# A change to a kernel

A Trainium2 kernel in raw Bass. Each change is traced through the code before it is run; then its result is given, and at the end why.

## The inputs

From the reference program:

~~~python
kernel_name = 'mk_metaformer_d1_conv_nhwc128_5a493d'
~~~

The reference program's inputs, by name, type and shape:

~~~text
x: float32 [1, 384, 384, 128]
L0_conv_mask: float32 [1, 384, 384]
L0_conv_norm_w: float32 [128]
L0_conv_norm_b: float32 [128]
L0_conv_W_left: float32 [128, 128]
L0_conv_W_right: float32 [128, 128]
L0_conv_W_left_gate: float32 [128, 128]
L0_conv_W_right_gate: float32 [128, 128]
L0_conv_W_out_gate: float32 [128, 128]
L0_conv_out_norm_w: float32 [128]
L0_conv_out_norm_b: float32 [128]
L0_conv_W_out: float32 [128, 128]
L0_ffn_gate_w: float32 [64, 128]
L0_ffn_gate_b: float32 [64]
L0_ffn_weight1: float32 [64, 129, 512]
L0_ffn_weight2: float32 [64, 513, 128]
~~~

## The kernel

This version passes the check below. Parts that the changes do not touch are left out, as marked.

~~~python
import concourse.bass as bass
from concourse import mybir
from contextlib import ExitStack
def metaformer_layer_kernel(
    nc: bass.Bass,
    x: bass.AP,
    mask: bass.AP,
    norm_w: bass.AP,
    norm_b: bass.AP,
    W_left: bass.AP,
    W_right: bass.AP,
    W_left_gate: bass.AP,
    W_right_gate: bass.AP,
    W_out_gate: bass.AP,
    out_norm_w: bass.AP,
    out_norm_b: bass.AP,
    W_out: bass.AP,
    gate_w: bass.AP,
    gate_b: bass.AP,
    weight1: bass.AP,
    weight2: bass.AP,
    out: bass.AP,
):
# ... lines 24 to 27 left out
    ALU = mybir.AluOpType
    ACT = mybir.ActivationFunctionType
    AX = mybir.AxisListType
    ds = bass.ds
    P = 128
    N = x.shape[1]
    D = x.shape[3]
    E = gate_w.shape[0]
    HF = weight1.shape[2]
    K = 8
    S = N * N
    NBLK = N // P
    TB = 8
    TU = TB // 2
    RB = N // TB
    NB = NBLK * RB
    CB = P // TB
    NCH = NB // CB
    EPS_C = 1e-6
    EPS = 1e-5
    HC = HF // P
    XG = 8
    EG = E // 2
# ... lines 51 to 55 left out
    with ctx:
        def sb(name, shape, dt):
            return ctx.enter_context(nc.sbuf_tensor(name, shape, dt))
        def pb(name, shape, dt):
            return ctx.enter_context(nc.psum_tensor(name, shape, dt))
        def sem(name):
            return ctx.enter_context(nc.semaphore(name))
        sides = nc.dram_tensor("sides", (2, NBLK, NBLK, P, D * P), bf16, kind="Internal").ap()
        arena = sb("arena", [P, 4 * D * P], bf16)
        stage = arena[:, :].rearrange("k (c s d i) -> k c s d i", c=2, s=2, d=D)
        right_res = arena[:, 0:2 * D * P].rearrange("k (t d j) -> k t d j", t=2, d=D)
        tri = arena[:, 2 * D * P:4 * D * P].rearrange("j (c i d) -> j c i d", c=2, i=P)
# ... lines 68 to 74 left out
        def piece(*shape):
            n = 1
            for v in shape:
                n *= v
            flat = work[:, at[0]:at[0] + n]
            at[0] += n
            names = "abc"[:len(shape)]
            return flat.rearrange(f"p ({' '.join(names)}) -> p {' '.join(names)}",
                                  **{k: v for k, v in zip(names, shape)})
        tout = piece(2, TB, D)
        xin = piece(2, TB, D)
        xh, xnt, on, gated, tt = (piece(2, TU * D) for _ in range(5))
# ... lines 87 to 103 left out
        bst = sb("bst", [P, 2 * TB, 6], fp32)
        tmp = sb("tmp", [P, 3, 2 * TB], fp32)
        sm = sb("sm", [P, 2, 2, TB], fp32)
        xst = sb("xst", [P, 2, 2, TB], fp32)
        sm2 = sb("sm2", [P, 2, 2 * TB], fp32)
# ... lines 109 to 116 left out
        def carve(shape, dt=fp32):
            n = 1
            for v in shape:
                n *= v
            at = used[0]
            used[0] += n
            flat = work[:, at:at + n]
            if dt != fp32:
                flat = flat.bitcast(dt)
            if len(shape) == 2:
                return flat.rearrange("p (a b) -> p a b", a=shape[0])
            return flat
# ... lines 129 to 148 left out
        V_PICKED, V_VAR, V_U, V_PT, V_OE, V_NEW = 16, 83, 84, 89, 96, 97
# ... lines 150 to 188 left out
        b_triout = sem("b_triout")
        b_bn = sem("b_bn")
        b_s1 = sem("b_s1")
        b_s2 = sem("b_s2")
        b_sm = sem("b_sm")
        b_arg = sem("b_arg")
        b_ost = sem("b_ost")
        b_ost1 = sem("b_ost1")
        b_on = sem("b_on")
        b_on1 = sem("b_on1")
        b_otp = sem("b_otp")
        b_onw = sem("b_onw")
        b_gated = sem("b_gated")
        b_y = sem("b_y")
        b_t = sem("b_t")
        b_rst = sem("b_rst")
# ... lines 205 to 238 left out
        def live(n):
            return not isinstance(n, int) or 0 <= n < NB
        def await_(eng, s, v):
            if not isinstance(v, int) or v > 0:
                eng.wait_ge(s, v)
        def pass_on(eng, s):
            eng.sem_inc(s, 1)
        def rows_of(b):
            return ds((b % RB) * TB, TB)
        def cols_of(b):
            return ds((b // RB) * P, P)
        block = ctx.enter_context(nc.Block())
        @block.sync
        def _(sp):
# ... lines 253 to 261 left out
            def load_x(b, slot):
                await_(sp, a_xh, 2 * (b - 4) + 2)
                sp.dma_start(x_slots[slot], x3[rows_of(b), cols_of(b), :].rearrange("i j d -> j i d")
                             ).then_inc(a_x[slot], 16)
            def load_xs(lo, hi):
                with sp.Fori(lo // 4, hi // 4) as q:
                    for slot in range(4):
                        load_x(4 * q + slot, slot)
# ... lines 270 to 272 left out
            def store_side(c, side, quarter, stored):
                n = D * P // 4
                sp.dma_start(sides[ds(side, 1), c // NBLK, c % NBLK, :, quarter * n:(quarter + 1) * n
                                   ].rearrange("s k n -> k (s n)"),
                             stage[:, (c + 1) % 2, ds(side, 1), quarter * D // 4:(quarter + 1) * D // 4, :
                                   ].rearrange("k s d i -> k (s d i)")).then_inc(stored, 16)
# ... lines 279 to 298 left out
            for quarter in range(4):
                store_side(NCH - 1, 1, quarter, a_last[1])
            def load_lr(eb, par, resident):
                c = eb // CB
                jb, ib = c // NBLK, c % NBLK
                at = (eb % CB) * TB * P
                await_(sp, b_tri, 2 * (eb - 2) + 2)
                sp.dma_start(lr[:, par, 0:3, :, :].rearrange("k q d i -> k q (d i)"),
                             sides[0, :, ds(ib, 1), :, ds(at, TB * P)].rearrange("t o k n -> k (t o) n")
                             ).then_inc(b_lr[par], 16)
                sp.dma_start(lr[:, par, 3, :, :].rearrange("k d i -> k (d i)"),
                             sides[1, 2, ds(jb, 1), :, ds(at, TB * P)].rearrange("o k n -> k (o n)")
                             ).then_inc(b_lr[par], 16)
                if resident:
                    sp.dma_start(right_res[:, :, ds((eb % CB) * TB, TB), :].rearrange("k t d j -> k t (d j)"),
                                 sides[1, 0:2, ds(jb, 1), :, ds(at, TB * P)].rearrange("t o k n -> k (t o) n")
                                 ).then_inc(b_res[par], 16)
            def load_x2(b, par):
                await_(sp, b_xh, 2 * (b - 2) + 2)
                pass_on(sp, s_sp)
                for h in range(2):
                    await_(sp, b_t, 2 * (b - 2) + h + 1)
                    pass_on(sp, s_sp)
                    sp.dma_start(xin[:, par, h * TU:(h + 1) * TU, :],
                                 x3[ds((b % RB) * TB + h * TU, TU), cols_of(b), :].rearrange("i j d -> j i d")
                                 ).then_inc(b_x[par][h], 16)
            def store_t(b, par):
                sp.wait_ge(b_t, 2 * b + 2)
                sp.dma_start(out3[rows_of(b), cols_of(b), :].rearrange("i j d -> j i d"), tout[:, par, :, :]
                             ).then_inc(b_store[par], 16)
            load_lr(0, 0, False)
            load_lr(1, 1, False)
            for quarter in range(4):
                store_side(NCH - 1, 0, quarter, a_last[0])
            load_x2(0, 0)
            load_x2(1, 1)
            with sp.Fori(1, CB // 2 + 1) as eb_2:
                for par in range(2):
                    load_lr(2 * eb_2 + par, par, False)
            sp.wait_ge(a_last[0], 64)
            sp.wait_ge(a_last[1], 64)
            LA = CB + 2
            for lo, hi, resident in [(0, 30, False), (30, 46, True), (46, 78, False), (78, 94, True),
                                     (94, NB - LA, False)]:
                with sp.Fori(lo // 2, hi // 2) as b_2:
                    b = 2 * b_2
                    for par in range(2):
                        load_lr(b + par + LA, par, resident)
                        load_x2(b + par + 2, par)
                        store_t(b + par, par)
            for b in range(NB - LA, NB - CB):
                load_x2(b + 2, b % 2)
                store_t(b, b % 2)
            def load_layer1(e, slot, s_load):
                sp.dma_start(experts[:, ds(slot, 1), 0, :].rearrange("d e h -> d (e h)"),
                             weight1[ds(e, 1), 0:D, :].rearrange("e d h -> d (e h)")).then_inc(s_load, 16)
            def load_layer2(e, slot, s_load):
                sp.dma_start(experts[:, ds(slot, 1), 1, :].rearrange("p e (c o) -> p (e c) o", c=HC),
                             weight2[ds(e, 1), 0:HF, :].rearrange("e (c h) o -> h (e c) o", c=HC)
                             ).then_inc(s_load, 16)
            sp.wait_ge(b_tri, 2 * NB)
            sp.wait_ge(b_on, NB - CB)
            sp.wait_ge(b_on1, NB - CB)
            def early_experts(q):
                for k in range(3):
                    load_layer1(3 * q + k, 3 * q + k, c_early)
                    load_layer2(3 * q + k, 3 * q + k, c_early)
            with sp.Fori(0, CB // 2 - 1) as q:
                early_experts(q)
                for par in range(2):
                    b = 2 * q + NB - CB + par
                    load_x2(b + 2, par)
                    store_t(b, par)
            early_experts(CB // 2 - 1)
            store_t(NB - 2, 0)
            store_t(NB - 1, 1)
            sp.wait_ge(b_on, NB)
            sp.wait_ge(b_on1, NB)
            with sp.Fori(0, XG) as e:
                load_layer1(3 * XG + e, 3 * XG + e, c_w3)
                load_layer2(3 * XG + e, 3 * XG + e, c_w3)
            sp.wait_ge(b_exp, NB)
            for par in range(2):
                sp.wait_ge(b_store[par], 16 * NB // 2)
# ... lines 383 to 388 left out
            for k in range(4):
                sp.wait_ge(c_l1, k + 1)
                with sp.Fori(0, XG) as e:
                    load_layer1(EG + k * XG + e, k * XG + e, c_w1[k])
            for k in range(4):
                sp.wait_ge(c_l2, k + 1)
                with sp.Fori(0, XG) as e:
                    load_layer2(EG + k * XG + e, k * XG + e, c_w2[k])
            sp.wait_ge(c_scatter, 64)
        @block.gpsimd
        def _(pool):
# ... lines 400 to 404 left out
            def norm_x(b, par, slot):
# ... lines 406 to 408 left out
                nc.gpsimd.tensor_scalar(xst[:, par, 1, :], sm[:, par, 1, :], (1.0 + EPS) / D, EPS * EPS_C,
                                        ALU.mult, ALU.add).then_inc(a_arg, 1)
                nc.gpsimd.tensor_scalar(xst[:, par, 0, :], sm[:, par, 0, :], -0.5, 0.0,
                                        ALU.mult, ALU.add)
# ... lines 413 to 417 left out
                for h in range(2):
                    await_(pool, a_tp, 2 * (b - 1) + h + 1)
                    pass_on(pool, s_pool)
                    for t in range(TU):
                        n = h * TU + t
                        last = nc.gpsimd.tensor_scalar(xh[:, h, t * D:(t + 1) * D], x_slots[slot][:, n, :],
                                                       xst[:, par, 0, n:n + 1], xst[:, par, 1, n:n + 1],
                                                       ALU.add, ALU.mult)
                    last.then_inc(a_xh, 1)
            pool.wait_ge(s_const, 1)
            for b in range(4):
                norm_x(b, b % 2, b)
            with pool.Fori(1, NB // 4) as q:
                for slot in range(4):
                    norm_x(4 * q + slot, slot % 2, slot)
            pool.wait_ge(a_keep, NB)
            def norm_x2(b, par, h):
# ... lines 435 to 438 left out
                if isinstance(b, int) and b == 0:
                    pool.wait_ge(a_tp, 2 * NB - 1 + h)
                else:
                    pool.wait_ge(b_xtp, 2 * (b - 1) + h + 1)
                pass_on(pool, s_pool)
                for t in range(TU):
                    n = h * TU + t
                    last = nc.gpsimd.tensor_scalar(xh[:, h, t * D:(t + 1) * D], xin[:, par, n, :],
                                                   xst[:, par, 0, n:n + 1], xst[:, par, 1, n:n + 1],
                                                   ALU.add, ALU.mult)
                last.then_inc(b_xh, 1)
            def batch_stats(b, par):
                pool.wait_ge(b_sm, b + 2)
                await_(pool, b_lgs, 2 * (b - 2))
                await_(pool, b_on, b)
                await_(pool, b_on1, b)
                pass_on(pool, s_pool)
                nc.gpsimd.tensor_scalar(st2[:, par, 1, :], sm2[:, 1, :], 1.0 / D, EPS, ALU.mult, ALU.add
                                        ).then_inc(b_arg, 1)
                nc.gpsimd.tensor_scalar(ost[:, par, 0, :], sm2[:, 0, TB:2 * TB], -0.5, 0.0, ALU.mult, ALU.add)
                pool.wait_ge(b_arg, b + 2)
                nc.gpsimd.tensor_tensor(tst[:, par, 1, :], tst[:, par, 1, :], mhalf[:, :], ALU.pow
                                        ).then_inc(b_rst, 1)
                nc.gpsimd.tensor_tensor(ost[:, par, 1, :], ost[:, par, 1, :], mhalf[:, :], ALU.pow
                                        ).then_inc(b_ost, 1)
                pool.wait_ge(b_ost, b + 2)
                nc.gpsimd.tensor_tensor(ost[:, par, 2, :], ost[:, par, 0, :], ost[:, par, 1, :], ALU.mult
                                        ).then_inc(b_ost1, 1)
            def step(b, par):
                if live(b + 1):
                    norm_x2(b + 1, 1 - par, 0)
                batch_stats(b, par)
                if live(b + 1):
                    norm_x2(b + 1, 1 - par, 1)
# ... lines 473 to 475 left out
            for b in range(4):
                step(b, b % 2)
            with pool.Fori(2, NB // 2 - 1) as b_2:
                step(2 * b_2, 0)
                step(2 * b_2 + 1, 1)
            for b in range(NB - 2, NB + 1):
                step(b, b % 2)
            pool.wait_ge(b_exp, NB)
            for par in range(2):
# ... lines 485 to 494 left out
            pool.wait_ge(c_v, V_VAR)
            nc.gpsimd.tensor_scalar(rst4[:, :], mv4[:, :, 1], 1.0, EPS, ALU.mult, ALU.add).then_inc(c_pool, 1)
            pool.wait_ge(c_pool, 1)
            nc.gpsimd.tensor_tensor(rst4[:, :], rst4[:, :], mhalf[:, 0:4], ALU.pow).then_inc(c_pool, 1)
# ... lines 499 to 512 left out
        def _(pe):
# ... lines 514 to 528 left out
            def transpose_x(u, h):
                pe.wait_ge(a_xh, u + 1)
                await_(pe, a_xn, u - 1)
                for t in range(TU):
                    last = nc.tensor.transpose(bank[h][:, t * P:(t + 1) * P], xh[:, h, t * D:(t + 1) * D],
                                               ident[:, :])
                last.then_inc(a_tp, 1)
            def project(u, h):
                pe.wait_ge(a_xn, u + 1)
                for t in range(TU):
                    await_(pe, a_side, 4 * (u - 1) + t + 1)
                    nc.tensor.matmul(bank[2 + t][:, :], xnt[:, h, t * P:(t + 1) * P], w_lr,
                                     start=True, stop=True).then_inc(a_lr, 1)
            pe.wait_ge(s_wcopy, 17)
            transpose_x(0, 0)
# ... lines 544 to 557 left out
            bxo = [bx, bo]
            def triangle(eb, par, h, resident):
                if h == 0:
                    pe.wait_ge(b_lr[par], 32 * (eb // 2) + 32)
                    if resident:
                        pe.wait_ge(b_res[par], (eb // (NBLK * CB) - 1) * (16 * CB // 2) + 16 * ((eb % CB) // 2) + 16)
                await_(pe, b_triout, 2 * eb + h)
                for q in range(TU):
                    dd = h * TU + q
                    d = (eb % CB) * TB + dd
                    o = be[:, q * P:(q + 1) * P]
                    for k in range(2):
                        nc.tensor.matmul(o, right_res[:, k, ds(d, 1), :].rearrange("k o j -> k (o j)"),
                                         lr[:, par, k, dd, :], start=(k == 0), stop=False)
                    last = nc.tensor.matmul(o, lr[:, par, 3, dd, :], lr[:, par, 2, dd, :], start=False, stop=True)
                last.then_inc(b_tri, 1)
            def transpose_x2(b, h):
                pe.wait_ge(b_xh, 2 * b + h + 1)
                if h == 0:
                    await_(pe, b_tt, 2 * (b - 1))
                else:
                    await_(pe, b_onw, 2 * b)
                for t in range(TU):
                    last = nc.tensor.transpose(bxo[h][:, t * P:(t + 1) * P], xh[:, h, t * D:(t + 1) * D],
                                               ident[:, :])
                last.then_inc(b_xtp, 1)
            def gate(b, h):
                pe.wait_ge(b_xn, 2 * b + h + 1)
                await_(pe, b_gated, 2 * (b - 1) + h + 1)
                nc.tensor.matmul(bg[h][:, :], w_og[:, :], xnt[:, h, :], start=True, stop=True).then_inc(b_gate, 1)
            def transpose_on(b, h):
                pe.wait_ge(b_on1 if h else b_on, b + 1)
                if h == 0:
                    pe.wait_ge(b_xn, 2 * b + 2)
                else:
                    pe.wait_ge(b_onw, 2 * b + 1)
                for t in range(TU):
                    last = nc.tensor.transpose(bo[:, t * P:(t + 1) * P], on[:, h, t * D:(t + 1) * D], ident[:, :])
                last.then_inc(b_otp, 1)
            def project_out(b, h):
                pe.wait_ge(b_gated, 2 * b + h + 1)
                await_(pe, b_t, 2 * b + h)
                for t in range(TU):
                    last = nc.tensor.matmul(by[:, t * D:(t + 1) * D], gated[:, h, t * P:(t + 1) * P], w_o[:, :],
                                            start=True, stop=True)
                last.then_inc(b_y, 1)
            def transpose_t(b, par, h):
                pe.wait_ge(b_t, 2 * b + h + 1)
                if h == 0:
                    pe.wait_ge(b_xn, 2 * NB if isinstance(b, int) and b == NB - 1 else 2 * b + 3)
                else:
                    pe.wait_ge(b_tt, 2 * b + 1)
                for t in range(TU):
                    last = nc.tensor.transpose(bx[:, t * P:(t + 1) * P], tout[:, par, h * TU + t, :], ident[:, :])
                last.then_inc(b_ttp, 1)
            def logits(b, h):
                pe.wait_ge(b_tt, 2 * b + h + 1)
                await_(pe, b_lgs, 2 * b + h)
                for t in range(TU):
                    at = (h * TU + t) * E
                    last = nc.tensor.matmul(bl[:, at:at + E], tt[:, h, t * P:(t + 1) * P], g_c[:, :],
                                            start=True, stop=True)
                last.then_inc(b_logit, 1)
            def transpose_logits(b):
                pe.wait_ge(b_lgs, 2 * b + 2)
                await_(pe, b_exp, b)
                for h in range(2):
                    for q in range(2):
                        at = (2 * h + q) * P
                        last = nc.tensor.transpose(blt[:, at:at + P], lgs[:, h, 2 * q * E:(2 * q + 2) * E],
                                                   ident[:, :])
                last.then_inc(b_ltp, 1)
            def step(b, par, tri=False, resident=False):
                if tri:
                    triangle(b + CB, par, 0, resident)
                if live(b):
                    transpose_x2(b, 1)
                if live(b - 2):
                    transpose_logits(b - 2)
                if live(b):
                    gate(b, 0)
                if live(b - 1):
                    transpose_t(b - 1, 1 - par, 0)
                if live(b):
                    transpose_on(b, 0)
                if tri:
                    triangle(b + CB, par, 1, resident)
                if live(b):
                    gate(b, 1)
                if live(b - 1):
                    transpose_t(b - 1, 1 - par, 1)
                if live(b):
                    transpose_on(b, 1)
                if live(b - 1):
                    logits(b - 1, 0)
                if live(b):
                    project_out(b, 0)
                if live(b - 1):
                    logits(b - 1, 1)
                if live(b + 1):
                    transpose_x2(b + 1, 0)
                if live(b):
                    project_out(b, 1)
            pe.wait_ge(a_side, 8 * NB)
            pe.wait_ge(b_resfirst, 64)
            for eb in range(2):
                for h in range(2):
                    triangle(eb, eb, h, False)
            with pe.Fori(1, CB // 2) as eb_2:
                for par in range(2):
                    for h in range(2):
                        triangle(2 * eb_2 + par, par, h, False)
            transpose_x2(0, 0)
            for b in range(4):
                step(b, b % 2, True)
            for lo, hi, tri_on, resident in [(4, 32, True, False), (32, 48, True, True), (48, 80, True, False),
                                             (80, 96, True, True), (96, 128, True, False),
                                             (128, NB - 2, False, False)]:
                with pe.Fori(lo // 2, hi // 2) as b_2:
                    for par in range(2):
                        step(2 * b_2 + par, par, tri_on, resident)
            for b in range(NB - 2, NB + 2):
                step(b, b % 2)
            pe.wait_ge(c_v, V_DIAG)
            pe.wait_ge(c_iota, 2)
            nc.tensor.matmul(bank[2][:, :], ones[0:E, 0:P], diag[0:E, :], start=True, stop=True).then_inc(c_row, 1)
            for s in range(4):
                pe.wait_ge(c_v, V_U + s)
# ... lines 686 to 688 left out
            for g in range(2):
                rows_g = slice(g * EG, (g + 1) * EG)
                for e in range(EG):
                    if e % XG == 0:
                        if g == 0:
                            pe.wait_ge(c_early, 3 * XG * 32)
                            if e == 3 * XG:
                                pe.wait_ge(c_w3, XG * 32)
                        else:
                            pe.wait_ge(c_w1[e // XG], XG * 16)
                    last = nc.tensor.matmul(bank[4][rows_g, :], pooled_d[:, g, e * EG:(e + 1) * EG],
# ... lines 700 to 723 left out
        def _(act):
            nw, nb_, ow, ob = (cols[:, n:n + 1] for n in range(4))
            def out_of_x(u, h):
                act.wait_ge(a_tp, u + 1)
                await_(act, a_lr, 4 * (u - 1))
                nc.scalar.activation(xnt[:, h, :], bank[h][:, :], ACT.Identity, bias=nb_, scale=nw
                                     ).then_inc(a_xn, 1)
            def sigmoids(u, h):
                for j in range(2):
                    for t in range(2):
                        act.wait_ge(a_lr, 4 * u + 2 * j + t + 1)
                        await_(act, a_side, 4 * (u - 1) + 2 * j + t + 1)
                        nc.scalar.activation(sig[:, j, t, :], bank[2 + 2 * j + t][:, 2 * D:4 * D], ACT.Sigmoid
                                             ).then_inc(a_sig, 1)
            act.wait_ge(s_wload, 16 * 14)
            act.wait_ge(s_wcopy, 17)
            out_of_x(0, 0)
            for b in range(2):
# ... lines 742 to 744 left out
                sigmoids(2 * b + 1, 1)
            with act.Fori(2, NB - 1, 1) as b:
                out_of_x(2 * b + 1, 1)
                sigmoids(2 * b, 0)
                out_of_x(2 * b + 2, 0)
                sigmoids(2 * b + 1, 1)
            out_of_x(2 * NB - 1, 1)
            sigmoids(2 * NB - 2, 0)
            sigmoids(2 * NB - 1, 1)
            bx, bg, be, bo, blt = bank[0], bank[1:3], bank[3], bank[4], bank[7]
            bxo = [bx, bo]
            def out_of_triangle(b, h, reused):
                eb = b + CB
                act.wait_ge(b_tri, 2 * eb + h + 1)
                if reused:
                    act.wait_ge(b_on, CB * (b // CB))
                nc.scalar.activation(
                    tri[:, ds((eb // CB + 1) % 2, 1), :, ds((eb % CB) * TB + h * TU, TU)].rearrange(
                        "j o i d -> j (o i) d"),
                    be[:, :].rearrange("j (d i) -> j i d", d=TU), ACT.Copy).then_inc(b_triout, 1)
            def norm_o1(b, par):
                act.wait_ge(b_ost1, b + 1)
                await_(act, b_otp, 2 * b)
                for t in range(TU):
                    n = TU + t
                    last = nc.scalar.activation(
                        on[:, 1, t * D:(t + 1) * D],
                        tri[:, ds((b // CB + 1) % 2, 1), ds((b % CB) * TB + n, 1), :].rearrange(
                            "j o i d -> j (o i d)"),
                        ACT.Identity, bias=ost[:, 1 - par, 2, n:n + 1], scale=ost[:, 1 - par, 1, n:n + 1])
                last.then_inc(b_on1, 1)
            def out_of_x2(b, h):
                act.wait_ge(b_xtp, 2 * b + h + 1)
                await_(act, b_gate, 2 * (b - 1) + h + 1)
                nc.scalar.activation(xnt[:, h, :], bxo[h][:, :], ACT.Identity, bias=nb_, scale=nw).then_inc(b_xn, 1)
            def gate_tanh(b, h):
                act.wait_ge(b_gate, 2 * b + h + 1)
                nc.scalar.activation(bg[h][:, :], bg[h][:, :], ACT.Tanh, scale=0.5).then_inc(b_tanh, 1)
            def out_of_on(b, h):
                act.wait_ge(b_otp, 2 * b + h + 1)
                await_(act, b_y, 2 * (b - 1) + h + 1)
                nc.scalar.activation(gated[:, h, :], bo[:, :], ACT.Identity, bias=ob, scale=ow).then_inc(b_onw, 1)
            def out_of_t(b, h):
                act.wait_ge(b_ttp, 2 * b + h + 1)
                await_(act, b_logit, 2 * (b - 1) + h + 1)
                nc.scalar.activation(tt[:, h, :], bx[:, :], ACT.Copy).then_inc(b_tt, 1)
            def exps(b):
                act.wait_ge(b_negm, b + 1)
                nc.scalar.activation(blt[:, :], blt[:, :], ACT.Exp, bias=negm[:, :],
                                     accum_out=csum[:, ds(b, 1)]).then_inc(b_exp, 1)
            def step(b, par, tri_on=False, reused=False):
                if live(b):
                    out_of_x2(b, 1)
                if tri_on:
                    out_of_triangle(b, 0, reused)
                if live(b):
                    gate_tanh(b, 0)
                if live(b - 1):
                    out_of_t(b - 1, 0)
                if live(b):
                    norm_o1(b, par)
                    out_of_on(b, 0)
                if tri_on:
                    out_of_triangle(b, 1, reused)
                if live(b):
                    gate_tanh(b, 1)
                if live(b - 1):
                    out_of_t(b - 1, 1)
                if live(b):
                    out_of_on(b, 1)
                if live(b - 2):
                    exps(b - 2)
                if live(b + 1):
                    out_of_x2(b + 1, 0)
            nc.scalar.activation(csum[:, 0:1], mhalf[:, 0:1], ACT.Exp)
            act.wait_ge(a_last[1], 64)
            with act.Fori(0, CB, 1) as eb0:
                for h in range(2):
                    act.wait_ge(b_tri, 2 * eb0 + h + 1)
                    nc.scalar.activation(tri[:, 1, :, ds(eb0 * TB + h * TU, TU)],
                                         be[:, :].rearrange("j (d i) -> j i d", d=TU), ACT.Copy
                                         ).then_inc(b_triout, 1)
            act.wait_ge(a_last[0], 64)
            out_of_x2(0, 0)
            for b in range(4):
                step(b, b % 2, True)
            for lo, hi, tri_on, reused in [(4, CB, True, False), (CB, NB - CB, True, True),
                                           (NB - CB, NB - 2, False, False)]:
                with act.Fori(lo // 2, hi // 2) as b_2:
                    for par in range(2):
                        step(2 * b_2 + par, par, tri_on, reused)
            for b in range(NB - 2, NB + 2):
                step(b, b % 2)
            act.wait_ge(c_v, V_TOP)
            nc.scalar.activation(wexp[:, :], cand[:, :, 0], ACT.Exp, bias=negtop[:, :]).then_inc(c_act, 1)
            act.wait_ge(c_v, V_M2)
            nc.scalar.activation(hm[0:E, :], both[0:E, :, 16], ACT.Exp, bias=neg2[0:E, :]).then_inc(c_act, 1)
            nc.scalar.activation(ev[0:E, :], v8[0:E, :], ACT.Exp, bias=neg2[0:E, :]).then_inc(c_act, 1)
            for g in range(2):
                act.wait_ge(c_hb, g + 1)
                nc.scalar.activation(hid[g * EG:(g + 1) * EG, :], hpre[g * EG:(g + 1) * EG, :], ACT.Gelu
                                     ).then_inc(c_gelu, 1)
        @block.vector
        def _(dve):
            dests = [w_lr[:, n * D:(n + 1) * D] for n in range(4)] + [w_og[:, :]]
            for n in range(15):
# ... lines 851 to 854 left out
                elif n == 5:
                    nc.vector.tensor_scalar(w_o[:, :], src, 0.5, None, ALU.mult).then_inc(s_wcopy, 1)
                else:
                    m = n - 6
                    nc.vector.tensor_copy(mask_t[:, m % NBLK, (m // NBLK) * P:(m // NBLK + 1) * P], src
                                          ).then_inc(s_wcopy, 1)
                if n == 5:
                    nc.vector.reduce_sum(negm[0:E, :], wraw[0:E, 6, :], axis=AX.X).then_inc(s_gmean, 1)
                    dve.wait_ge(s_gmean, 1)
                    nc.vector.tensor_scalar(tmp[0:E, 0, 0:1], negm[0:E, :], 1.0 / D, None, ALU.mult
                                            ).then_inc(s_gmean, 1)
                    dve.wait_ge(s_gmean, 2)
                    nc.vector.tensor_scalar(wraw[0:E, 7, :], wraw[0:E, 6, :], tmp[0:E, 0, 0:1], None,
                                            ALU.subtract).then_inc(s_gcen, 1)
            dve.wait_ge(s_wt, 16)
            nc.vector.tensor_copy(g_c[:, :], bank[1][:, 0:E]).then_inc(s_wcopy, 2)
            def moments(n, count, dst, s_1, s_2, s_out):
                nc.vector.tensor_tensor(tmp[:, 0, 0:n], bst[:, 0:n, 1], bst[:, 0:n, 4], ALU.subtract
                                        ).then_inc(s_1, 1)
                nc.vector.tensor_tensor(dst[:, 0, :], bst[:, 0:n, 1], bst[:, 0:n, 4], ALU.add)
                nc.vector.tensor_tensor(tmp[:, 1, 0:n], bst[:, 0:n, 2], bst[:, 0:n, 5], ALU.add)
                dve.wait_ge(s_1, count)
                nc.vector.scalar_tensor_tensor(tmp[:, 2, 0:n], tmp[:, 0, 0:n], D / 4.0, tmp[:, 0, 0:n],
                                               ALU.mult, ALU.mult).then_inc(s_2, 1)
                dve.wait_ge(s_2, count)
                nc.vector.tensor_tensor(dst[:, 1, :], tmp[:, 1, 0:n], tmp[:, 2, 0:n], ALU.add).then_inc(s_out, 1)
            def tile_stats(b, slot, t):
                if t == 0:
                    dve.wait_ge(a_x[slot], 16 * (b // 4) + 16)
                last = nc.vector.bn_stats(bst[:, t, :], x_slots[slot][:, t, :])
                if t == TB - 1:
                    last.then_inc(a_bn, 1)
            def end_stats(b, slot):
                await_(dve, a_pow, b - 1)
                dve.wait_ge(a_bn, b + 1)
                moments(TB, b + 1, sm[:, slot % 2, :, :], a_s1, a_s2, a_sm)
            def stage_sides(b, stored, stats_too=None):
                if stored:
                    dve.wait_ge(a_store, 8 * 16 * ((b - CB) // CB))
                c = b // CB
                for n in range(TB):
                    dve.wait_ge(a_sig, TB * b + n + 1)
                    i = (b % RB) * TB + n
                    il = (b % CB) * TB + n
                    nc.vector.scalar_tensor_tensor(
                        stage[:, ds((c + 1) % 2, 1), :, :, ds(il, 1)].rearrange("k o s d i -> k (o s) (d i)"),
                        bank[2 + n % 4][:, 0:2 * D].rearrange("k (s d) -> k s d", s=2),
                        mask_t[:, ds(b // RB, 1), ds(i, 1)].rearrange("k o i -> k (o i)"),
                        sig[:, (n // 2) % 2, n % 2, :].rearrange("k (s d) -> k s d", s=2),
                        ALU.mult, ALU.mult).then_inc(a_side, 1)
                    if stats_too is not None:
                        tile_stats(b + 3, stats_too, n)
                if stats_too is not None:
                    end_stats(b + 3, stats_too)
            dve.wait_ge(s_wcopy, 17)
            nc.vector.memset(bst[:, :, :], 0.0).then_inc(s_dve, 1)
            dve.wait_ge(s_dve, 1)
            for b in range(3):
# ... lines 913 to 915 left out
            for b in range(4):
                stage_sides(b, False, (b + 3) % 4)
            for lo, hi, stored in [(4, 2 * CB, False), (2 * CB, NB - 4, True)]:
                with dve.Fori(lo // 4, hi // 4) as q:
                    for k in range(4):
                        stage_sides(4 * q + k, stored, (k + 3) % 4)
            for b in range(NB - 4, NB):
                stage_sides(b, True, (b + 3) % 4 if b + 3 < NB else None)
            bg, by, bl, blt = bank[1:3], bank[5], bank[6], bank[7]
            def maxima(b):
                dve.wait_ge(b_ltp, b + 1)
                pass_on(dve, s_dve)
                nc.vector.max(m8[:, :], blt[:, :]).then_inc(b_m8, 1)
                dve.wait_ge(b_m8, b + 1)
                nc.vector.tensor_copy(cand[:, ds(b, 1), :], m8[:, :].rearrange("p (o k) -> p o k", o=1))
                nc.vector.max_index(i8[:, :], m8[:, :], blt[:, :]).then_inc(b_i8, 1)
                await_(dve, b_exp, b)
                nc.vector.tensor_scalar(negm[:, :], m8[:, 0:1], -1.0, None, ALU.mult).then_inc(b_negm, 1)
                dve.wait_ge(b_i8, b + 1)
                nc.vector.tensor_copy(cidx[:, ds(b, 1), :], i8[:, :].rearrange("p (o k) -> p o k", o=1)
                                      ).then_inc(b_keep, 1)
            def batch_stats(b, par):
                if live(b + 1):
                    dve.wait_ge(b_triout, 2 * CB * ((b + 1) // CB) + 2 * CB)
                    for t in range(TB):
                        last = nc.vector.bn_stats(bst[:, TB + t, :], tri_tile(b + 1, t))
                if live(b - 1):
                    dve.wait_ge(b_t, 2 * b)
                    for t in range(TB):
                        last = nc.vector.bn_stats(bst[:, t, :], tout[:, 1 - par, t, :])
                last.then_inc(b_bn, 1)
                dve.wait_ge(b_bn, b + 2)
                moments(2 * TB, b + 2, sm2, b_s1, b_s2, b_sm)
            def gates(b, h):
                dve.wait_ge(b_tanh, 2 * b + h + 1)
                dve.wait_ge(b_onw, 2 * b + h + 1)
                nc.vector.scalar_tensor_tensor(gated[:, h, :], bg[h][:, :], 1.0, gated[:, h, :], ALU.add, ALU.mult
                                               ).then_inc(b_gated, 1)
            def scale_logits(b, par, h):
                dve.wait_ge(b_logit, 2 * b + h + 1)
                dve.wait_ge(b_rst, b + 3)
                await_(dve, b_ltp, b)
                nc.vector.tensor_tensor(
                    lgs[:, h, :].rearrange("p (t e) -> p t e", t=TU),
                    bl[:, h * TU * E:(h + 1) * TU * E].rearrange("p (t e) -> p t e", t=TU),
                    tst[:, 1 - par, 1, h * TU:(h + 1) * TU].unsqueeze(2).broadcast_to([P, TU, E]), ALU.mult
                ).then_inc(b_lgs, 1)
            def residual(b, par, h):
                dve.wait_ge(b_y, 2 * b + h + 1)
                if h == 0:
                    await_(dve, b_store[par], 16 * (b // 2))
                await_(dve, b_ttp, 2 * (b - 2) + h + 1)
                nc.vector.tensor_tensor(tout[:, par, h * TU:(h + 1) * TU, :],
                                        by[:, :].rearrange("p (t d) -> p t d", t=TU),
                                        xin[:, par, h * TU:(h + 1) * TU, :], ALU.add).then_inc(b_t, 1)
            def tri_tile(b, t):
                return tri[:, ds((b // CB + 1) % 2, 1), ds((b % CB) * TB + t, 1), :].rearrange("j o i d -> j (o i d)")
            def norm_o(b, par):
                dve.wait_ge(b_ost, b + 1)
                await_(dve, b_otp, 2 * (b - 1) + 1)
                for t in range(TU):
                    last = nc.vector.tensor_scalar(on[:, 0, t * D:(t + 1) * D], tri_tile(b, t),
                                                   ost[:, 1 - par, 0, t:t + 1],
                                                   ost[:, 1 - par, 1, t:t + 1], ALU.add, ALU.mult)
                last.then_inc(b_on, 1)
            def step(b, par):
                if live(b - 1) or live(b + 1):
                    batch_stats(b, par)
                if live(b - 2):
                    maxima(b - 2)
                if live(b):
                    gates(b, 0)
                if live(b - 1):
                    scale_logits(b - 1, 1 - par, 0)
                if live(b):
                    gates(b, 1)
                    residual(b, par, 0)
                if live(b - 1):
                    scale_logits(b - 1, 1 - par, 1)
                if live(b + 1):
                    norm_o(b + 1, 1 - par)
                if live(b):
                    residual(b, par, 1)
            batch_stats(-1, 1)
            norm_o(0, 0)
            for b in range(4):
                step(b, b % 2)
            with dve.Fori(2, NB // 2 - 1) as b_2:
                step(2 * b_2, 0)
                step(2 * b_2 + 1, 1)
            for b in range(NB - 2, NB + 2):
                step(b, b % 2)
            count = [0]
            def done(ins):
                count[0] += 1
                ins.then_inc(c_v, 1)
                dve.wait_ge(c_v, count[0])
            def mark(value):
                assert count[0] == value, (count[0], value)
# ... lines 1015 to 1136 left out
_INS = ['x', 'L0_conv_mask', 'L0_conv_norm_w', 'L0_conv_norm_b', 'L0_conv_W_left', 'L0_conv_W_right',
# ... lines 1138 to 1140 left out
def kernel(**inputs):
# ... lines 1142 to 1147 left out
    for name in _INS:
        a = _np.ascontiguousarray(inputs[name])
        arrays[f"in_{name}_dram"] = a
        args.append(nc.dram_tensor(f"in_{name}_dram", a.shape, _mybir.dt.from_np(a.dtype), kind="ExternalInput").ap())
    shape = inputs["x"].shape
    args.append(nc.dram_tensor("out_0_dram", shape, _mybir.dt.float32, kind="ExternalOutput").ap())
# ... lines 1154 to 1157 left out
~~~

## The check

Each version is built for the chip and then run in the instruction-level simulator with its race detector on. The run must end, and the outputs must be finite and agree with the reference within bounds. A version can fail by a data race, a semaphore race, a deadlock, NaN or inf, wrong values, a read of memory that it has not written, or a refusal by the build. The simulator fills memory that was never written with NaN and refuses most reads of bytes that still belong to an earlier tile.

## Change 1, to the kernel above

~~~diff
--- before.py
+++ after.py
@@ -195,6 +195,7 @@
         b_ost = sem("b_ost")
         b_ost1 = sem("b_ost1")
         b_on = sem("b_on")
+        b_on0 = sem("b_on0")
         b_on1 = sem("b_on1")
         b_otp = sem("b_otp")
         b_onw = sem("b_onw")
@@ -335,17 +336,20 @@
             with sp.Fori(1, CB // 2 + 1) as eb_2:
                 for par in range(2):
                     load_lr(2 * eb_2 + par, par, False)
+            load_lr(CB + 2, 0, False)
             sp.wait_ge(a_last[0], 64)
             sp.wait_ge(a_last[1], 64)
-            LA = CB + 2
-            for lo, hi, resident in [(0, 30, False), (30, 46, True), (46, 78, False), (78, 94, True),
-                                     (94, NB - LA, False)]:
-                with sp.Fori(lo // 2, hi // 2) as b_2:
-                    b = 2 * b_2
-                    for par in range(2):
-                        load_lr(b + par + LA, par, resident)
-                        load_x2(b + par + 2, par)
-                        store_t(b + par, par)
+            LA = CB + 3
+            def step(b, par, resident):
+                load_lr(b + LA, 1 - par, resident)
+                load_x2(b + 2, par)
+                store_t(b, par)
+            step(0, 0, False)
+            for lo, hi, resident in [(1, 29, False), (29, 45, True), (45, 77, False), (77, 93, True),
+                                     (93, NB - LA, False)]:
+                with sp.Fori((lo - 1) // 2, (hi - 1) // 2) as b_2:
+                    for k in range(2):
+                        step(2 * b_2 + 1 + k, 1 - k, resident)
             for b in range(NB - LA, NB - CB):
                 load_x2(b + 2, b % 2)
                 store_t(b, b % 2)
@@ -358,6 +362,7 @@
                              ).then_inc(s_load, 16)
             sp.wait_ge(b_tri, 2 * NB)
             sp.wait_ge(b_on, NB - CB)
+            sp.wait_ge(b_on0, NB - CB)
             sp.wait_ge(b_on1, NB - CB)
             def early_experts(q):
                 for k in range(3):
@@ -373,6 +378,7 @@
             store_t(NB - 2, 0)
             store_t(NB - 1, 1)
             sp.wait_ge(b_on, NB)
+            sp.wait_ge(b_on0, NB)
             sp.wait_ge(b_on1, NB)
             with sp.Fori(0, XG) as e:
                 load_layer1(3 * XG + e, 3 * XG + e, c_w3)
@@ -451,6 +457,7 @@
                 pool.wait_ge(b_sm, b + 2)
                 await_(pool, b_lgs, 2 * (b - 2))
                 await_(pool, b_on, b)
+                await_(pool, b_on0, b)
                 await_(pool, b_on1, b)
                 pass_on(pool, s_pool)
                 nc.gpsimd.tensor_scalar(st2[:, par, 1, :], sm2[:, 1, :], 1.0 / D, EPS, ALU.mult, ALU.add
@@ -588,6 +595,8 @@
             def transpose_on(b, h):
                 pe.wait_ge(b_on1 if h else b_on, b + 1)
                 if h == 0:
+                    pe.wait_ge(b_on0, b + 1)
+                if h == 0:
                     pe.wait_ge(b_xn, 2 * b + 2)
                 else:
                     pe.wait_ge(b_onw, 2 * b + 1)
@@ -629,7 +638,7 @@
                 last.then_inc(b_ltp, 1)
             def step(b, par, tri=False, resident=False):
                 if tri:
-                    triangle(b + CB, par, 0, resident)
+                    triangle(b + CB + 1, 1 - par, 0, resident)
                 if live(b):
                     transpose_x2(b, 1)
                 if live(b - 2):
@@ -640,12 +649,11 @@
                     transpose_t(b - 1, 1 - par, 0)
                 if live(b):
                     transpose_on(b, 0)
-                if tri:
-                    triangle(b + CB, par, 1, resident)
-                if live(b):
                     gate(b, 1)
                 if live(b - 1):
                     transpose_t(b - 1, 1 - par, 1)
+                if tri:
+                    triangle(b + CB + 1, 1 - par, 1, resident)
                 if live(b):
                     transpose_on(b, 1)
                 if live(b - 1):
@@ -667,16 +675,18 @@
                 for par in range(2):
                     for h in range(2):
                         triangle(2 * eb_2 + par, par, h, False)
+            for h in range(2):
+                triangle(CB, 0, h, False)
             transpose_x2(0, 0)
-            for b in range(4):
+            for b in range(3):
                 step(b, b % 2, True)
-            for lo, hi, tri_on, resident in [(4, 32, True, False), (32, 48, True, True), (48, 80, True, False),
-                                             (80, 96, True, True), (96, 128, True, False),
-                                             (128, NB - 2, False, False)]:
-                with pe.Fori(lo // 2, hi // 2) as b_2:
-                    for par in range(2):
-                        step(2 * b_2 + par, par, tri_on, resident)
-            for b in range(NB - 2, NB + 2):
+            for lo, hi, tri_on, resident in [(3, 31, True, False), (31, 47, True, True), (47, 79, True, False),
+                                             (79, 95, True, True), (95, NB - CB - 1, True, False),
+                                             (NB - CB - 1, NB - 1, False, False)]:
+                with pe.Fori((lo - 1) // 2, (hi - 1) // 2) as b_2:
+                    for k in range(2):
+                        step(2 * b_2 + 1 + k, 1 - k, tri_on, resident)
+            for b in range(NB - 1, NB + 2):
                 step(b, b % 2)
             pe.wait_ge(c_v, V_DIAG)
             pe.wait_ge(c_iota, 2)
@@ -753,26 +763,27 @@
             sigmoids(2 * NB - 1, 1)
             bx, bg, be, bo, blt = bank[0], bank[1:3], bank[3], bank[4], bank[7]
             bxo = [bx, bo]
-            def out_of_triangle(b, h, reused):
-                eb = b + CB
+            def out_of_triangle(eb, h, reused):
                 act.wait_ge(b_tri, 2 * eb + h + 1)
                 if reused:
-                    act.wait_ge(b_on, CB * (b // CB))
+                    act.wait_ge(b_on, CB * ((eb - CB) // CB))
+                    act.wait_ge(b_on1, CB * ((eb - CB) // CB))
                 nc.scalar.activation(
                     tri[:, ds((eb // CB + 1) % 2, 1), :, ds((eb % CB) * TB + h * TU, TU)].rearrange(
                         "j o i d -> j (o i) d"),
                     be[:, :].rearrange("j (d i) -> j i d", d=TU), ACT.Copy).then_inc(b_triout, 1)
-            def norm_o1(b, par):
-                act.wait_ge(b_ost1, b + 1)
-                await_(act, b_otp, 2 * b)
-                for t in range(TU):
-                    n = TU + t
+            def norm_o1(b, par, h):
+                if h == 0:
+                    act.wait_ge(b_ost1, b + 1)
+                await_(act, b_otp, 2 * (b - 1) + h + 1)
+                for t in range(TU) if h else range(2, TU):
+                    n = h * TU + t
                     last = nc.scalar.activation(
-                        on[:, 1, t * D:(t + 1) * D],
+                        on[:, h, t * D:(t + 1) * D],
                         tri[:, ds((b // CB + 1) % 2, 1), ds((b % CB) * TB + n, 1), :].rearrange(
                             "j o i d -> j (o i d)"),
                         ACT.Identity, bias=ost[:, 1 - par, 2, n:n + 1], scale=ost[:, 1 - par, 1, n:n + 1])
-                last.then_inc(b_on1, 1)
+                last.then_inc(b_on1 if h else b_on0, 1)
             def out_of_x2(b, h):
                 act.wait_ge(b_xtp, 2 * b + h + 1)
                 await_(act, b_gate, 2 * (b - 1) + h + 1)
@@ -795,27 +806,27 @@
             def step(b, par, tri_on=False, reused=False):
                 if live(b):
                     out_of_x2(b, 1)
-                if tri_on:
-                    out_of_triangle(b, 0, reused)
-                if live(b):
                     gate_tanh(b, 0)
                 if live(b - 1):
                     out_of_t(b - 1, 0)
                 if live(b):
-                    norm_o1(b, par)
+                    norm_o1(b, par, 1)
+                if tri_on:
+                    out_of_triangle(b + CB + 1, 0, reused)
+                if live(b):
                     out_of_on(b, 0)
-                if tri_on:
-                    out_of_triangle(b, 1, reused)
-                if live(b):
                     gate_tanh(b, 1)
                 if live(b - 1):
                     out_of_t(b - 1, 1)
+                if tri_on:
+                    out_of_triangle(b + CB + 1, 1, reused)
                 if live(b):
                     out_of_on(b, 1)
                 if live(b - 2):
                     exps(b - 2)
                 if live(b + 1):
                     out_of_x2(b + 1, 0)
+                    norm_o1(b + 1, 1 - par, 0)
             nc.scalar.activation(csum[:, 0:1], mhalf[:, 0:1], ACT.Exp)
             act.wait_ge(a_last[1], 64)
             with act.Fori(0, CB, 1) as eb0:
@@ -825,15 +836,18 @@
                                          be[:, :].rearrange("j (d i) -> j i d", d=TU), ACT.Copy
                                          ).then_inc(b_triout, 1)
             act.wait_ge(a_last[0], 64)
+            for h in range(2):
+                out_of_triangle(CB, h, False)
             out_of_x2(0, 0)
-            for b in range(4):
+            norm_o1(0, 0, 0)
+            for b in range(3):
                 step(b, b % 2, True)
-            for lo, hi, tri_on, reused in [(4, CB, True, False), (CB, NB - CB, True, True),
-                                           (NB - CB, NB - 2, False, False)]:
-                with act.Fori(lo // 2, hi // 2) as b_2:
-                    for par in range(2):
-                        step(2 * b_2 + par, par, tri_on, reused)
-            for b in range(NB - 2, NB + 2):
+            for lo, hi, tri_on, reused in [(3, CB - 1, True, False), (CB - 1, NB - CB - 1, True, True),
+                                           (NB - CB - 1, NB - 1, False, False)]:
+                with act.Fori((lo - 1) // 2, (hi - 1) // 2) as b_2:
+                    for k in range(2):
+                        step(2 * b_2 + 1 + k, 1 - k, tri_on, reused)
+            for b in range(NB - 1, NB + 2):
                 step(b, b % 2)
             act.wait_ge(c_v, V_TOP)
             nc.scalar.activation(wexp[:, :], cand[:, :, 0], ACT.Exp, bias=negtop[:, :]).then_inc(c_act, 1)
@@ -922,15 +936,18 @@
             for b in range(NB - 4, NB):
                 stage_sides(b, True, (b + 3) % 4 if b + 3 < NB else None)
             bg, by, bl, blt = bank[1:3], bank[5], bank[6], bank[7]
-            def maxima(b):
+            def take_maxima(b):
                 dve.wait_ge(b_ltp, b + 1)
                 pass_on(dve, s_dve)
                 nc.vector.max(m8[:, :], blt[:, :]).then_inc(b_m8, 1)
+            def keep_maxima(b):
                 dve.wait_ge(b_m8, b + 1)
                 nc.vector.tensor_copy(cand[:, ds(b, 1), :], m8[:, :].rearrange("p (o k) -> p o k", o=1))
+            def find_maxima(b):
                 nc.vector.max_index(i8[:, :], m8[:, :], blt[:, :]).then_inc(b_i8, 1)
                 await_(dve, b_exp, b)
                 nc.vector.tensor_scalar(negm[:, :], m8[:, 0:1], -1.0, None, ALU.mult).then_inc(b_negm, 1)
+            def keep_index(b):
                 dve.wait_ge(b_i8, b + 1)
                 nc.vector.tensor_copy(cidx[:, ds(b, 1), :], i8[:, :].rearrange("p (o k) -> p o k", o=1)
                                       ).then_inc(b_keep, 1)
@@ -944,8 +961,19 @@
                     for t in range(TB):
                         last = nc.vector.bn_stats(bst[:, t, :], tout[:, 1 - par, t, :])
                 last.then_inc(b_bn, 1)
+                if live(b - 2):
+                    take_maxima(b - 2)
                 dve.wait_ge(b_bn, b + 2)
-                moments(2 * TB, b + 2, sm2, b_s1, b_s2, b_sm)
+                nc.vector.tensor_tensor(tmp[:, 0, :], bst[:, :, 1], bst[:, :, 4], ALU.subtract).then_inc(b_s1, 1)
+                nc.vector.tensor_tensor(sm2[:, 0, :], bst[:, :, 1], bst[:, :, 4], ALU.add)
+                nc.vector.tensor_tensor(tmp[:, 1, :], bst[:, :, 2], bst[:, :, 5], ALU.add)
+                dve.wait_ge(b_s1, b + 2)
+                nc.vector.scalar_tensor_tensor(tmp[:, 2, :], tmp[:, 0, :], D / 4.0, tmp[:, 0, :],
+                                               ALU.mult, ALU.mult).then_inc(b_s2, 1)
+                if live(b - 2):
+                    keep_maxima(b - 2)
+                dve.wait_ge(b_s2, b + 2)
+                nc.vector.tensor_tensor(sm2[:, 1, :], tmp[:, 1, :], tmp[:, 2, :], ALU.add).then_inc(b_sm, 1)
             def gates(b, h):
                 dve.wait_ge(b_tanh, 2 * b + h + 1)
                 dve.wait_ge(b_onw, 2 * b + h + 1)
@@ -973,7 +1001,7 @@
             def norm_o(b, par):
                 dve.wait_ge(b_ost, b + 1)
                 await_(dve, b_otp, 2 * (b - 1) + 1)
-                for t in range(TU):
+                for t in range(2):
                     last = nc.vector.tensor_scalar(on[:, 0, t * D:(t + 1) * D], tri_tile(b, t),
                                                    ost[:, 1 - par, 0, t:t + 1],
                                                    ost[:, 1 - par, 1, t:t + 1], ALU.add, ALU.mult)
@@ -981,10 +1009,15 @@
             def step(b, par):
                 if live(b - 1) or live(b + 1):
                     batch_stats(b, par)
+                elif live(b - 2):
+                    take_maxima(b - 2)
+                    keep_maxima(b - 2)
                 if live(b - 2):
-                    maxima(b - 2)
+                    find_maxima(b - 2)
                 if live(b):
                     gates(b, 0)
+                if live(b - 2):
+                    keep_index(b - 2)
                 if live(b - 1):
                     scale_logits(b - 1, 1 - par, 0)
                 if live(b):
~~~

### Trace

1. Hunks in order.
- New semaphore `b_on0`.
- SP: extra `load_lr(CB + 2, 0, False)`, `LA = CB + 3`, loops start at odd b, `lr` slot `1 - par`.
- SP: waits on `b_on0` at `NB - CB` and `NB`.
- Pool `batch_stats`: waits `b_on0 >= b`.
- PE `transpose_on(b, 0)`: waits `b_on0`.
- PE `step`: triangle of `b + CB + 1` into `be`, prologue `triangle(CB, 0, h)`, new ranges.
- ACT: `out_of_triangle(eb, ...)` with a `b_on1` wait; `norm_o1(b, par, h)` also writes `on[:, 0]` tiles 2 and 3; new order and ranges.
- DVE: `maxima` split in four (`m8`, `i8`, `blt`, `negm`), `moments` inlined on `tmp`, `sm2`; `norm_o` covers tiles 0 and 1.

2. Sizes. `D / 4.0` and `CB = 16` give D = 128. The old PE bound 128 stands for `NB - CB`, so NB = 144, NBLK = 3, RB = 48.

3. SP ranges. LA = 19. The prologue loads eb 0..17, then 18 in slot 0. `step(0, 0)` loads eb 19 in slot 1. Range (1,29) runs `Fori(0,14)`: b = 1..28, par = 1 - k = b % 2; eb = 20..47, slot `1 - par` = eb % 2. Resident ranges give b = 29..44 and 77..92, eb 48..63 and 96..111, as before. The last range runs `Fori(46,62)`: b = 93..124, eb up to 143. The tail `range(125,128)` follows. Every eb is loaded once in its own parity, so the `b_lr` counts hold.

4. PE and ACT ranges. PE prologue covers eb 0..16; steps 0..2 cover 17..19; (31,47) gives eb 48..63 resident; (79,95) gives 96..111; (95,127) ends at b = 126, eb 143. (127,143) runs b = 127..142, where `live(b + 1)` reaches 143, valid. ACT `reused` starts at b = 15, eb 32, the first rewrite of `tri` slot 1. Counts agree.

5. Can the prologue block? PE `triangle(16, 0, 1)` needs `b_triout >= 33`, raised by `out_of_triangle(16, 0)` after `a_last[0] >= 64`. Those stores are issued before SP's `load_lr` loop and wait on nothing here. `load_lr(18)` needs `b_tri >= 34`, which needs only eb 16 in `lr`. ACT `norm_o1(0, 0, 0)` needs `b_ost1 >= 1`, from DVE `batch_stats(-1, 1)` (`b_triout >= 32`) and a Pool call in lines left out. No cycle shows.

6. Steady state, b = 5. PE `triangle(22, 1, 0)` at the top of step 5 needs `b_triout >= 44`, the copy (21,1) in ACT step 4, whose needs lie in PE step 4. `triangle(22, 1, 1)` needs copy (22,0), which follows `norm_o1(5, 1, 1)` on ACT; that waits `b_otp >= 10`, from PE step 4. ACT `norm_o1(6, 0, 0)` at the end of step 5 needs `b_ost1 >= 7` from Pool `batch_stats(5)`, which waits `b_on0 >= 5`, already met. SP `load_lr(24)` waits `b_tri >= 46`, PE step 5, and `load_x2(7)` behind it is needed only by `transpose_x2(7, 0)` late in step 6. The chain moves.

7. DVE order. `take_maxima(b - 2)` waits `b_ltp >= b - 1` inside `batch_stats(b)`, ahead of `b_sm`. PE `transpose_logits(b - 2)` comes early in step b and needs `b_lgs >= 2b - 2` from DVE step b - 1, `b_exp` from earlier, and `b_xh` for `transpose_x2(b, 1)` from Pool step b - 1. No wait on `b_sm >= b + 2` stands before it. `find_maxima` follows the `b_m8` wait of `keep_maxima`. Inlined `moments` keeps the same waits and `tmp` is 2·TB wide. In step 145 the `elif` branch runs take and keep for block 143.

8. `on` and `ost`. ACT's new writes to `on[:, 0]` wait `b_otp >= 2(b-1)+1`, the read by `transpose_on(b - 1, 0)`. PE waits both `b_on` and `b_on0`. `norm_o1(b, par, 1)` lost its own `b_ost1` wait, but `norm_o1(b, par, 0)` waited on it earlier on the same queue. Pool's rewrite of `ost` waits on all three counters. Closed.

9. Reuse of `tri`. Is every reader of the old chunk finished before `out_of_triangle` overwrites it? eb 32 is written in ACT step 15, into slot `(2 + 1) % 2 = 1`, all `i`, columns 0..3 then 4..7. Slot 1 holds chunk 0, read by blocks 0..15. The readers of block 15:
- DVE `bn_stats` in step 14 and `norm_o(15)`: `b_on >= 16` covers both.
- ACT `norm_o1(15, 1, 1)`, tiles 4..7: `act.wait_ge(b_on1, CB * ((eb - CB) // CB))` = 16, raised by its last instruction, issued earlier in step 15.
- ACT `norm_o1(15, 1, 0)`, tiles 2 and 3, at the end of step 14: it increments `b_on0`, and `out_of_triangle(32, 0)` has no `b_on0` wait.

10. Does another wait cover tiles 2 and 3? `b_tri >= 65` comes from `triangle(32, ., 0)` at the top of PE step 15, before `transpose_on(15, 0)`, so PE has seen only `b_on0 >= 15`. `b_ttp` for `out_of_t(14, 0)` also precedes `transpose_on(15, 0)`. `b_on >= 16` comes from DVE step 14, behind Pool `batch_stats(14)`, which saw `b_on0 >= 14`. That leaves `b_on1 >= 16`. The Trainium skill, PSUM — Partial Sum Buffer, states that ScalarE's queue is strict FIFO and that an update attached to an engine instruction fires on its completion. `norm_o1(15, 1, 0)` stands on that queue well before the instruction raising `b_on1` to 16, and it only reads `tri`. The kernel's own `last.then_inc` over four activations rests on the same order. The wait on `b_on1` therefore covers these reads. The second half, `out_of_triangle(32, 1)`, follows `out_of_on(15, 0)`, whose `b_otp` wait passes through PE's `b_on0 >= 16`.

11. Later reuse. For eb 33..47 the wait value stays 16 and chunk 0 has no more readers. eb 48 in step 31 waits 32 for chunk 1 in slot 0, same pattern. DVE's read of chunk 1 in step 15 waits `b_triout >= 64`, copy (31,1), now done in ACT step 14. Prologue eb 16 writes slot 0 after `a_last[0] >= 64`, as the old step 0 did.

12. `m8` and `i8` reuse. `take_maxima(b)` writes `m8` after `find_maxima(b - 1)`. `keep_index(b - 1)` waited `b_i8`, covering `max_index`; `b_ltp >= b + 1` comes after PE's `b_exp >= b`, after ACT's `b_negm >= b`, which covers the `negm` read. `i8` is rewritten after `b_m8` and `b_s2` waits on later DVE instructions than `keep_index`. One more semaphore is small growth; the total is left out.

13. Weighing. Loop counts, parities and resident ranges agree, and no wait cycle was found. The riskiest new access is `out_of_triangle(32, 0)` overwriting `tri` slot 1 after `norm_o1(15, 1, 0)`, closed by `act.wait_ge(b_on1, ...)` through ScalarE's queue order. A data race there is the most likely failure if that order is not credited. Parts of `kernel`, `norm_x` and `norm_x2` are left out and not judged. The forecast is a pass.

Verdict before the run: it passes the check (chance of passing: 72 in 100).

### Result

The version passed the check.

## Why change 1 passed

A near version failed with a data race:

~~~text
RaceCondition: Single-core race (core 0)
WRITE(arena) without proper synchronization with prior op READ(arena) which is Activation instruction #1728, but this WRITE is only synchronized with Activation instructions through #1727.
Prior Instruction I-8068 : ACT Activation out=[dt.float32@work_set+6400:[[12032, 128], [1, 128]]] in=[dt.bfloat16@arena_set:R[Activation_tmp_8066][[65536, 128], [1, 128]], dt.float32@st2_set+42:[[96, 128], [1, 1]], dt.float32@st2_set+26:[[96, 128], [1, 1]], 0] func=ActivationFunctionType.Identity 
[cut]
~~~

From that version to this one:

~~~diff
--- before.py
+++ after.py
@@ -768,4 +768,5 @@
                 if reused:
                     act.wait_ge(b_on, CB * ((eb - CB) // CB))
+                    act.wait_ge(b_on1, CB * ((eb - CB) // CB))
                 nc.scalar.activation(
                     tri[:, ds((eb // CB + 1) % 2, 1), :, ds((eb % CB) * TB + h * TU, TU)].rearrange(
~~~

The change has ScalarE copy a triangle half into `tri` in the same step as its last reads of the old chunk. For eb = 32, in step 15, the order is `norm_o1(15, 1, 1)` and then directly `out_of_triangle(32, 0, True)`, which writes slot (32 // 16 + 1) % 2 = 1, all `i`, columns 0..3. That overlaps block 15's tiles.

The near version's message shows a write to `arena` synchronized with Activation instructions only through #1727, while #1728 reads `arena`. I-8068 is an Identity activation with bias and scale at offsets 42 and 26 of a 96-wide row, which fits `norm_o1` reading `ost` at parity 0 (`1 - par`), n = 2, for an odd block. That is the first read of `norm_o1(b, par, 0)`, likely block 15; the write is likely the `out_of_triangle` copy, whose line is cut.

The rule comes from the message: queue order alone does not order a ScalarE read before a ScalarE write; a wait or an explicit drain must. `act.wait_ge(b_on1, CB * ((eb - CB) // CB))` waits for 16, raised by the last activation of `norm_o1(15, 1, 1)`, which is the last on the queue of both groups of reads. The original kernel was protected by `out_of_on(15, 1)`, whose `b_otp >= 32` wait passes through PE's `b_on1 >= 16`. Chip behaviour: not run.

The trace in hindsight. Steps 9 and 10 decided it: they isolated the reads of tiles 2 and 3 by `norm_o1(15, 1, 0)` and closed them with the `b_on1` wait. Step 10 is right in "Pool `batch_stats(14)`, which saw `b_on0 >= 14`". `norm_o(15)` waits `b_ost >= 16`; `batch_stats(b)` raises `b_ost` to b + 2, so the call is right, and 14 is the value in `await_(pool, b_on0, b)`. Step 6 is false in two details: `1 - par` is 0 for b = 5, so the calls are `triangle(22, 0, 0)` and `triangle(22, 0, 1)`; and `load_x2(7)` is needed by more than `transpose_x2(7, 0)`, since Pool issues `norm_x2(7, 1, 0)` before `batch_stats(6)`, whose `b_rst` increment `scale_logits(5, ...)` in DVE step 6 waits for. Neither detail changes its finding. The result settles step 13's doubt: the detector credits a later activation's increment for earlier reads on that queue. Step 2 does not derive D: `D / 4.0` and `CB = 16` fix no value for it, though the `arena` row of 65536 = 4 * D * P in the message gives 128; step 5 rested on a left-out Pool call.

To carry over. When a reordering puts an engine's write into a reused buffer shortly after that engine's own reads of it, list every read group and check that the write waits, directly or through another engine, on an increment from the last read or a later compute instruction of that queue. The race detector does not accept program order alone for such a pair on ScalarE.
